# A change to a kernel

A Trainium2 kernel in raw Bass. Each change is traced through the code before it is run; then its result is given, and at the end why.

## The inputs

From the reference program:

~~~python
kernel_name = 'mk_perceiver_d2_seqx_r8_e2c65c'
~~~

The reference program's inputs, by name, type and shape:

~~~text
x: float32 [4, 128, 128]
ctx_1024: float32 [4, 2048, 128]
L0_xattn_Wq: float32 [128, 128]
L0_xattn_bq: float32 [128]
L0_xattn_Wk: float32 [128, 128]
L0_xattn_bk: float32 [128]
L0_xattn_Wv: float32 [128, 128]
L0_xattn_bv: float32 [128]
L0_xattn_Wo: float32 [128, 128]
L0_xattn_bo: float32 [128]
L0_attn_W_in: float32 [128, 512]
L0_attn_conv_w: float32 [256, 1, 4]
L0_attn_conv_b: float32 [256]
L0_attn_W_x: float32 [256, 40]
L0_attn_W_dt: float32 [8, 256]
L0_attn_b_dt: float32 [256]
L0_attn_A_log: float32 [256, 16]
L0_attn_D: float32 [256]
L0_attn_W_out: float32 [256, 128]
L0_ffn_w_gate: float32 [512, 128]
L0_ffn_w_up: float32 [512, 128]
L0_ffn_w_down: float32 [128, 512]
L1_xattn_Wg: float32 [128, 128]
L1_xattn_bg: float32 [128]
L1_xattn_Wo: float32 [128, 128]
L1_xattn_bo: float32 [128]
L1_attn_w_qkv: float32 [384, 128]
L1_attn_w_proj: float32 [128, 128]
L1_attn_b_proj: float32 [128]
L1_attn_rel_bias_table: float32 [32, 16]
L1_ffn_W1: float32 [512, 128]
L1_ffn_b1: float32 [512]
L1_ffn_W2: float32 [128, 512]
L1_ffn_b2: float32 [128]
~~~

## The kernel

This version passes the check below. Parts that the changes do not touch are left out, as marked.

~~~python
from contextlib import ExitStack
import concourse.bass as bass
from concourse import mybir
ALU = mybir.AluOpType
ACT = mybir.ActivationFunctionType
F32 = mybir.dt.float32
BF16 = mybir.dt.bfloat16
AX = mybir.AxisListType.X
P = 128
NB = 4
D = 128
T = NB * P
NH, HD = 16, 8
HG = 4
NG = NH // HG
KEYS = 2048
NC = KEYS // P
# ... lines 18 to 21 left out
INNER = 512
IC = INNER // P
NDA = 4
# ... lines 25 to 31 stand in the diff
BC = 2 * NS
DBC = 3 * BC + DTR
EARLY = [("x", T), ("ident", P), ("wqT", D), ("wkT", D), ("wvT", D), ("woT", D), ("head_rows", D)]
COLS = [("bq", 1), ("bk", 1), ("bv", 1), ("head_mask", HG), ("conv_w", DH * CONV), ("conv_b", DH), ("b_dt", DH), ("d_skip", DH),
# ... lines 36 to 40 left out
def places(fields):
    at, out = 0, {}
    for name, width in fields:
        out[name] = (at, at + width)
        at += width
    return out, at
def two_layers(nc, early, cols, late, rows, ctx_T, ctx, out):
    st = ExitStack()
    with st:
        def sb(name, shape, dt=F32):
            return st.enter_context(nc.sbuf_tensor(name, shape, dt))
# ... lines 52 to 68 left out
        ident = E("ident")
        ctx_T_sb = sb("ctx_T_sb", [P, NB, NC, P])
# ... lines 71 to 74 left out
        X = [E("x").rearrange("p (b d) -> p b d", b=NB)]
        X += [sb(f"x{i}", [P, NB, D])[:, :, :] for i in range(1, 7)]
        xb = sb("xb", [P, NB, D])
        stats = sb("stats", [P, NB, 6])
        mv = sb("mv", [P, NB, 2])
        lnv = sb("lnv", [P, NB])
        rstd = sb("rstd", [P, NB])
        xn = sb("xn", [P, NB, D])
        xn_T = sb("xn_T", [P, T])
        ones = sb("ones", [P, P])
        eps_col = sb("eps_col", [P, 1])
        round_col = sb("round_col", [P, 1])
        ident_b = sb("ident_b", [P, P], BF16)
        one_hot_b = sb("one_hot_b", [P, BC], BF16)
        v_T = sb("v_T", [P, P])
# ... lines 90 to 96 stand in the diff
        inv_T = sb("inv_T", [NH, P])
        o_T = sb("o_T", [P, P])
        attn_T = sb("attn_T", [P, 2, P])
        region = sb("region", [P, REGION])
        used = {}
        def turn(branch, shape, dt=F32, at=None):
            size = 1
            for n in shape:
                size *= n
            words = size if dt == F32 else size // 2
            at = used.get(branch, 0) if at is None else at
            used[branch] = at + words
            assert used[branch] <= REGION, (branch, used[branch])
            flat = region[:, at:at + words]
            if dt != F32:
                flat = flat.bitcast(dt)
            if len(shape) == 1:
                return flat
            names = "abcdef"[:len(shape)]
            return flat.rearrange(f"p ({' '.join(names)}) -> p {' '.join(names)}", **dict(zip(names, shape)))
        decay = turn("ssm", [NDA, T])
        xi = turn("ssm", [DH, NB, CONV - 1 + P])
        wz = turn("heads", [2, HG, NG, HG, HD], at=used["ssm"])
        u = turn("ssm", [DH, T])
        gate = turn("ssm", [DH, T])
        bc_parts = sb("bc_parts", [3 * BC, T], BF16)
        delta = turn("ssm", [DH, T])
        du = turn("ssm", [DH, T])
        a_neg = sb("a_neg", [P, DH, NS])
        loop_at = used["ssm"]
        conv = turn("ssm", [DH, 2, T])
        sp = turn("ssm", [DH, 3, T])
        bc_rest = turn("ssm", [T])
        dt_low = turn("ssm", [T])
        state = turn("ssm", [3, T], at=loop_at)
        c_sb = turn("ssm", [2, T])
        read = turn("ssm", [3, T])
        y1 = turn("ssm", [DH, T])
        y2 = turn("ssm", [DH, T])
# ... lines 136 to 139 left out
        q_heads = turn("heads", [HG, T], at=loop_at + 1024)
        probs_T = turn("heads", [2 * NG, HG, P])
# ... lines 142 to 151 left out
        q_rnd = turn("swiglu", [NB, D])
        xq = sb("xq", [P, NB, D], BF16)
        xq_T = sb("xq_T", [P, T], BF16)
        sw = turn("swiglu", [2, INNER])
        hid = turn("swiglu", [2, INNER])
        h_abs = sb("h_abs", [P, NB])
        h_step = sb("h_step", [P, NB])
        h_inv = sb("h_inv", [P, NB])
        h_mul = sb("h_mul", [P, NB])
        h_out = sb("h_out", [P, NB])
# ... lines 162 to 168 stand in the diff
        top_c = sb("top_c", [P, NB])
        shift = sb("shift", [P, NB])
        part_sum = sb("part_sum", [P, NB, 4])
        sums = sb("sums", [P, NB])
        inv = sb("inv", [P, NB])
        p2 = turn("gated", [2, 4, 512])
        p2_T = turn("gated", [2, 4, P])
        mix_T = turn("gated", [2, P])
        g_T = turn("gated", [T])
        rel_bias = turn("gated", [NH, P])
# ... lines 179 to 183 left out
        t1 = turn("mlp", [NB, D])
        t2 = turn("mlp", [NB, D])
        h_T = turn("mlp", [IC, T])
        h_ext = sb("h_ext", [P, 2, IC])
        h_r1 = turn("mlp", [IC, T])
# ... lines 189 to 201 stand in the diff
            g_ps g_sb g_scores c_gate_ps c_gate row_max shift p2 p2T p2T_sb mix mix_sb fin
            ext ext_ps ext_diag rng zs xq8 xq8T xq8T_sb hid_ps hid_sb h_round h_q down8""".split()
        S = {n: sem("s_" + n) for n in names}
        ctx_T_in = [sem(f"s_ctx_T_in{b}") for b in range(NB)]
        ctx_in = [sem(f"s_ctx_in{b}") for b in range(NB)]
        def done(ins, name):
            return ins.then_inc(S[name], 1)
        block = st.enter_context(nc.Block())
        @block.sync
        def _(sp_):
            sp_.dma_start(early_sb[:, :], early).then_inc(S["early_in"], 16)
# ... lines 213 to 215 left out
            for b in range(2):
                sp_.dma_start(ctx_T_sb[:, b, :, :], ctx_T[b]).then_inc(ctx_T_in[b], 16)
            sp_.dma_start(late_sb[:, :], late).then_inc(S["late_in"], 16)
            for b in range(2, NB):
                sp_.dma_start(ctx_T_sb[:, b, :, :], ctx_T[b]).then_inc(ctx_T_in[b], 16)
# ... lines 221 to 226 left out
            sp_.wait_ge(S["x_ready"], 2 * NB)
            by_query = bass.AP(bias_dram, P - 1, [[REL + 1, P], [P * (REL + 2), NH], [1, P]])
            sp_.dma_start(rel_bias[:, :, :], by_query).then_inc(S["bias_in"], 16)
            for b in range(NB):
                sp_.wait_ge(S["x_ready"], 5 * NB + b + 1)
                sp_.dma_start(out[b], X[6][:, b, :]).then_inc(S["stored"], 16)
            sp_.wait_ge(S["stored"], 16 * NB)
        @block.gpsimd
        def _(pool):
            steps = [0]
            def link(ins):
                done(ins, "pool_step")
                steps[0] += 1
                pool.wait_ge(S["pool_step"], steps[0])
            done(pool.memset(ones[:, :], 1.0), "ones_set")
            done(pool.memset(k_groups[:, :, :].rearrange("p g k -> p (g k)"), 0.0), "pads")
            link(pool.memset(wz[:, :, :, :, :, :].rearrange("p i j g k d -> p (i j g k d)"), 0.0))
# ... lines 244 to 246 left out
            def add_bias(i, name, n):
                pool.wait_ge(S["rows_in"], 16)
                if i:
                    pool.wait_ge(S["x_ready"], NB * i)
                else:
                    pool.wait_ge(S["early_in"], 16)
                done(pool.tensor_tensor(xb[:, :, :], X[i], row(name)[:, None, :].to_broadcast([P, NB, D]), ALU.add),
                     "xb_ready")
            pool.wait_ge(S["early_in"], 16)
            for i, name in enumerate(("wkT", "wvT")):
                for j in range(HG):
                    done(pool.tensor_copy(wz[:, i, j, :, j, :],
                                          E(name).rearrange("p (g k d) -> p g k d", g=NG, k=HG)[:, :, j, :]), "wz")
# ... lines 260 to 262 left out
            for i, name in enumerate(w_names):
                top_q = 1.0 if i < 3 else 127.0
                link(pool.tensor_scalar(w_tmp[:, 0, :], L(name), w_inv[:, i:i + 1], ROUND, ALU.mult, ALU.add))
                link(pool.tensor_scalar(w_tmp[:, 1, :], w_tmp[:, 0, :], -ROUND, top_q, ALU.add, ALU.min))
                done(pool.tensor_scalar(wq[i][:, :], w_tmp[:, 1, :], -top_q, None, ALU.max), "w_quant")
            for k in range(NS * DH):
# ... lines 269 to 273 left out
                done(pool.tensor_tensor(read[:, k % 3, :], state[:, k % 3, :], c_sb[:, n % 2, :], ALU.mult), "read")
# ... lines 275 to 278 left out
        def _(act):
            steps = [0]
            def link(ins):
# ... lines 282 to 294 stand in the diff
                for g in range(NG):
                    rows = slice(32 * g, 32 * g + 32)
                    ins = act.activation(k_groups[rows, g, v * P:v * P + P], bank[6][rows, 0:P], ACT.Identity,
                                         bias=C("bk")[rows, :])
# ... lines 299 to 305 stand in the diff
                        act.wait_ge(S["neg_max"], w + 1)
                        if w >= 3:
# ... lines 308 to 343 stand in the diff
                done(act.activation(xi[:, hf, :, CONV - 1:], bank[hf][:, :].rearrange("p (b t) -> p b t", b=NB),
                                    ACT.Copy), "xi_sb")
            act.wait_ge(S["res_ps"], DH)
            for hf in range(DH):
                done(act.activation(gate[:, hf, :], bank[2 + hf][:, :], ACT.Silu), "gate_sb")
            for hf in range(DH):
                act.wait_ge(S["conv"], hf + 1)
                done(act.activation(u[:, hf, :], conv[:, hf, 1, :], ACT.Silu, bias=C("conv_b", hf)), "u")
            act.preload_act_table_set("natural_log_exp_and_others")
            act.wait_ge(S["dbc_ps"], 1)
            done(act.activation(dt_low[96:96 + DTR, :], bank[6][96:96 + DTR, :], ACT.Copy), "dt_sb")
            done(act.activation(bc_parts[:, :], bank[6][0:3 * BC, :], ACT.Copy), "bc_hi")
            for hf in range(DH):
                act.wait_ge(S["dt_ps"], hf + 1)
                done(act.activation(sp[:, hf, 0, :], bank[4 + hf][:, :], ACT.Identity, bias=C("b_dt", hf)), "sp_z")
                act.wait_ge(S["sp_z"], hf + 1)
                link(act.activation(sp[:, hf, 1, :], sp[:, hf, 0, :], ACT.Abs))
                link(act.activation(sp[:, hf, 2, :], sp[:, hf, 1, :], ACT.Exp, scale=-1.0))
                done(act.activation(sp[:, hf, 1, :], sp[:, hf, 2, :], ACT.Ln, bias=1.0), "sp_exp")
            act.wait_ge(S["delta"], DH)
            act.wait_ge(S["a_neg"], 1)
            for k in range(NS * DH):
                n, hf = k // DH, k % DH
                if hf == 0:
# ... lines 368 to 370 left out
                    done(act.activation(c_sb[:, n % 2, :], bank[2 + n % 2][:, :], ACT.Copy), "c_sb")
                if k >= NDA:
                    act.wait_ge(S["state"], k - NDA + 1)
# ... lines 374 to 380 stand in the diff
            act.wait_ge(S["q_gate"], 1)
            for b in range(NB + 1):
                if b < NB:
# ... lines 384 to 386 left out
                    done(act.activation(sw[:, b % 2, :], bank[1 + b % 2][:, :], ACT.Silu, scale=q_gate[:, b:b + 1]),
                         "silu")
                if b >= 1:
                    c = b - 1
                    act.wait_ge(S["hqT"], c + 1)
                    if c >= 2:
                        act.wait_ge(S["down"], c - 1)
# ... lines 394 to 401 stand in the diff
                act.wait_ge(S["shift"], b + 1)
                for g in range(4):
                    if b >= 2:
                        act.wait_ge(S["p2T"], 4 * (b - 2) + g + 1)
                    done(act.activation(p2[:, b % 2, g, :], bank[g][:, :], ACT.Exp, bias=shift[:, b:b + 1],
                                        accum_out=part_sum[:, b, g:g + 1]), "p2")
                act.wait_ge(S["mix"], 4 * (b + 1))
# ... lines 409 to 423 stand in the diff
            act.wait_ge(S["zs"], 1)
            for c in range(IC):
                act.wait_ge(S["hid_ps"], c + 1)
                done(act.activation(h_T[:, c, :], bank[c][:, :], ACT.Gelu, scale=zs[:, 0, 5:6],
                                    bias=C("b1", c)), "hid_sb")
            act.wait_ge(S["zs"], 2)
            for c in range(IC):
                done(act.activation(h_r1[:, c, :], h_T[:, c, :], ACT.Identity, scale=zs[:, 1, 1:2], bias=round_col[:, :]),
                     "h_round")
        @block.vector
        def _(dve):
            steps = [0]
            def link(ins):
# ... lines 437 to 456 stand in the diff
                    ins = dve.tensor_copy(v_heads[:, b, j, :, j, :], src[:, :, j, :])
                return ins
            def keys_values(v):
                dve.wait_ge(S["v_tok_ps"], v + 1)
                done(place_values(v, bank[6][:, 2 * P:3 * P]), "v_sb")
            def weight_steps():
                dve.wait_ge(S["late_in"], 16)
                for i, name in enumerate(w_names):
                    done(dve.tensor_reduce(w_red[:, i:i + 1], L(name), AX, ALU.add if i < 3 else ALU.max,
# ... lines 466 to 469 left out
                link(dve.tensor_scalar(w_scale[:, 0:3], bank[6][:, 0:3], 1.0 / (INNER * D), 1e-5, ALU.mult, ALU.max))
                done(dve.tensor_scalar(w_diag[:, :], ident[0:2, 0:2], w_pair[:, 0:1], None, ALU.mult), "w_diag")
                dve.wait_ge(S["w_all"], 1)
                link(dve.tensor_scalar(w_scale[:, 3:5], bank[6][:, 8:10], INV127, 1e-8, ALU.mult, ALU.max))
                done(dve.reciprocal(w_inv[:, :], w_scale[:, :]), "w_scaled")
            def queries(ph, b):
                dve.wait_ge(S["q_ps"], ph + 1)
                dve.wait_ge(S["cols_in"], 16)
                cols = slice(b * P, b * P + P)
                for j in range(HG):
                    if ph == 0:
                        ins = dve.tensor_scalar(q_heads[:, j, cols], bank[5][:, cols], C("bq"), C("head_mask", j),
                                                ALU.add, ALU.mult)
                    else:
                        ins = dve.tensor_scalar(q_heads[:, j, cols], bank[5][:, cols], C("head_mask", j), None,
                                                ALU.mult)
# ... lines 486 to 506 stand in the diff
                        dve.wait_ge(S["scores"], w + 1)
                        src = bank[t % 3][:, :].rearrange("p (h k) -> p h k", h=HG)
                        if ph == 0:
                            if w >= 4:
                                dve.wait_ge(S["probs"], w - 3)
                            done(dve.tensor_reduce(neg_max[:, w % 4, :], src, AX, ALU.max, negate=True), "neg_max")
                        else:
# ... lines 514 to 526 stand in the diff
                        dve.wait_ge(S["kv_ps"], NB + 2)
                        done(place_values(t - 1, bank[7][:, (t - 1) * P:t * P]), "v_sb")
                    if 0 <= t - 2 < 4 * NB:
                        w = ph * 16 + t - 2
                        dve.wait_ge(S["probs_T_ps"], w + 1)
                        if w // NG >= 2:
                            dve.wait_ge(S["pv"], w // NG - 1)
                        done(dve.tensor_copy(probs_T[:, w % (2 * NG)].rearrange("p h k -> p (h k)"),
                                             bank[3 + w % 2][:, :]), "probs_T_sb")
                    if t % NG == 0 and 4 <= t <= 4 * NB:
                        v = ph * NB + (t - 4) // NG
                        dve.wait_ge(S["probs"], 4 * v + 4)
                        if v >= 2:
                            dve.wait_ge(S["invT_ps"], v - 1)
                        done(dve.reciprocal(inv_sum[:, v % 2, :], row_sum[:, v % 2, :]), "inv_sum")
                    if t % NG == 1 and 5 <= t <= 4 * NB + 1:
                        v = ph * NB + (t - 5) // NG
                        dve.wait_ge(S["invT_ps"], v + 1)
                        if v >= 1:
                            dve.wait_ge(S["spread_ps"], v)
                        done(dve.tensor_copy(inv_T[:, :], bank[7][0:NH, 0:P]), "invT_sb")
                    if ph == 0 and t % NG == 3 and t // NG + 1 < NB:
                        keys_values(t // NG + 1)
                    if ph == 0 and t == 3 * NG + 2:
                        weight_steps()
            def range_of_all(i, pair):
                dve.wait_ge(S["ext_ps"], 2 * i + 1)
                link(dve.tensor_reduce(ext_row[:, i:i + 1], bank[7][0:2, 384:512], AX, ALU.max))
                done(dve.tensor_scalar(ext_diag[:, i, :], ident[0:2, 0:2], ext_row[:, i:i + 1], None, ALU.mult), "ext_diag")
                dve.wait_ge(S["ext_ps"], 2 * i + 2)
                link(dve.tensor_copy(rng[:, i, :], bank[7][:, 256:258]))
            def affine_scale(i, w):
                z = zs[:, i, :]
                link(dve.tensor_tensor(z[:, 6:7], rng[:, i, 0:1], rng[:, i, 1:2], ALU.add))
                link(dve.tensor_scalar(z[:, 0:1], z[:, 6:7], INV255, 1e-8, ALU.mult, ALU.max))
                link(dve.reciprocal(z[:, 1:2], z[:, 0:1]))
                link(dve.tensor_tensor(z[:, 5:6], z[:, 0:1], w_scale[:, w:w + 1], ALU.mult))
                link(dve.tensor_scalar(z[:, 7:8], rng[:, i, 1:2], z[:, 1:2], ROUND, ALU.mult, ALU.add))
                link(dve.tensor_scalar(z[:, 6:7], z[:, 7:8], -ROUND, -128.0, ALU.add, ALU.add))
                link(dve.tensor_scalar(z[:, 2:3], z[:, 6:7], -128.0, 127.0, ALU.max, ALU.min))
                link(dve.tensor_scalar(z[:, 3:4], z[:, 2:3], -1.0, ROUND - 128.0, ALU.mult, ALU.add))
                done(dve.tensor_scalar(z[:, 4:5], z[:, 2:3], -1.0, ROUND + 127.0, ALU.mult, ALU.add), "zs")
                dve.wait_ge(S["zs"], i + 1)
# ... lines 570 to 581 stand in the diff
                acc = [conv[:, hf, j, :].rearrange("p (b t) -> p b t", b=NB) for j in range(2)]
                link(dve.tensor_scalar(acc[0], taps[0], C("conv_w", hf * CONV), None, ALU.mult))
                link(dve.scalar_tensor_tensor(acc[1], taps[1], C("conv_w", hf * CONV + 1), acc[0], ALU.mult, ALU.add))
                link(dve.scalar_tensor_tensor(acc[0], taps[2], C("conv_w", hf * CONV + 2), acc[1], ALU.mult, ALU.add))
                done(dve.scalar_tensor_tensor(acc[1], taps[3], C("conv_w", hf * CONV + 3), acc[0], ALU.mult, ALU.add),
                     "conv")
            dve.wait_ge(S["bc_hi"], 1)
            for lo_row in (BC, 2 * BC):
                rest = bank[6] if lo_row == BC else bc_rest
                rows3 = [(BC, 2 * BC), (2 * BC, 3 * BC)] if lo_row == BC else [(2 * BC, 3 * BC)]
                for r0, r1 in rows3:
                    link(dve.tensor_tensor(bc_rest[r0:r1, :], rest[r0:r1, :], bc_parts[r0:r1, :], ALU.subtract))
                    link(dve.tensor_copy(bc_parts[r0:r1, :], bc_rest[r0:r1, :]))
            done(dve.tensor_copy(bc_rest[0:BC, 0:1], bc_rest[BC:2 * BC, 0:1]), "bc_parts")
            for hf in range(DH):
# ... lines 597 to 599 left out
                done(dve.tensor_tensor(delta[:, hf, :], du[:, hf, :], sp[:, hf, 1, :], ALU.add), "delta")
            dve.wait_ge(S["delta"], DH)
            dve.wait_ge(S["u"], DH)
            for hf in range(DH):
                link(dve.tensor_tensor(du[:, hf, :], delta[:, hf, :], u[:, hf, :], ALU.mult))
            for k in range(NS * DH):
# ... lines 606 to 610 left out
                done(dve.tensor_tensor(drive[:, :], du[:, hf, :], bank[n % 2][:, :], ALU.mult), "drive")
# ... lines 612 to 615 left out
                done(dve.tensor_tensor_scan(state[:, k % 3, :], decay[:, k % NDA, :], drive[:, :], 0.0,
                                            ALU.mult, ALU.add), "state")
            dve.wait_ge(S["gate_sb"], DH)
            for hf in range(DH):
                dve.wait_ge(S["y"], DH * (NS - 1) + hf + 1)
                link(dve.scalar_tensor_tensor(y1[:, hf, :], u[:, hf, :], C("d_skip", hf), bank[6 + hf][:, :],
                                              ALU.mult, ALU.add))
                done(dve.tensor_tensor(y2[:, hf, :], y1[:, hf, :], gate[:, hf, :], ALU.mult), "y2")
            for b in range(NB):
                dve.wait_ge(S["out_ps"], b + 1)
                done(dve.tensor_tensor(X[2][:, b, :], bank[b][:, 0:P], X[1][:, b, :], ALU.add), "x_ready")
            layer_norm(2)
            dve.wait_ge(S["xn"], 3 * NB)
            link(dve.tensor_reduce(q_abs[:, :], xn[:, :, :], AX, ALU.max, apply_absolute_value=True))
            link(dve.tensor_scalar(q_step[:, :], q_abs[:, :], 1e-5, None, ALU.max))
            link(dve.reciprocal(q_inv[:, :], q_step[:, :]))
            link(dve.tensor_scalar(q_mul[:, :], q_inv[:, :], 127.0, None, ALU.mult))
            for b in range(NB):
                link(dve.tensor_scalar(q_rnd[:, b, :], xn[:, b, :], q_mul[:, b:b + 1], ROUND, ALU.mult, ALU.add))
            done(dve.tensor_scalar(xq[:, :, :], q_rnd[:, :, :], -ROUND, None, ALU.add), "xq")
            dve.wait_ge(S["w_scaled"], 1)
            done(dve.tensor_scalar(q_gate[:, :], q_step[:, :], w_scale[:, 0:1], INV127, ALU.mult, ALU.mult), "q_gate")
            link(dve.tensor_scalar(q_up[:, :], q_step[:, :], w_scale[:, 1:2], INV127, ALU.mult, ALU.mult))
            for b in range(NB):
# ... lines 640 to 642 left out
                done(dve.scalar_tensor_tensor(hid[:, r, :], bank[3 + r][:, :], q_up[:, b:b + 1], sw[:, r, :],
                                              ALU.mult, ALU.mult), "hid")
# ... lines 645 to 648 left out
                link(dve.tensor_scalar(h_mul[:, b:b + 1], h_inv[:, b:b + 1], 127.0, None, ALU.mult))
                link(dve.tensor_scalar(h_rnd[:, r, :], hid[:, r, :], h_mul[:, b:b + 1], ROUND, ALU.mult, ALU.add))
                if b >= 2:
                    dve.wait_ge(S["hqT"], b - 1)
                done(dve.tensor_scalar(hq[:, r, :], h_rnd[:, r, :], -ROUND, None, ALU.add), "hq")
                link(dve.tensor_scalar(h_out[:, b:b + 1], h_step[:, b:b + 1], w_scale[:, 2:3], INV127,
                                       ALU.mult, ALU.mult))
                if b >= 1:
                    dve.wait_ge(S["down"], b)
                    done(dve.scalar_tensor_tensor(X[3][:, b - 1, :], bank[0 if b % 2 else 7][:, 0:D],
                                                  h_out[:, b - 1:b], X[2][:, b - 1, :], ALU.mult, ALU.add), "x_ready")
            dve.wait_ge(S["down"], NB)
            done(dve.scalar_tensor_tensor(X[3][:, NB - 1, :], bank[7][:, 0:D],
                                          h_out[:, NB - 1:NB], X[2][:, NB - 1, :], ALU.mult, ALU.add), "x_ready")
            layer_norm(3)
# ... lines 664 to 666 left out
            def maxima(b):
# ... lines 668 to 672 left out
                link(dve.tensor_tensor(top_c[:, b:b + 1], top[:, b:b + 1], c_gate[:, b:b + 1], ALU.add))
                done(dve.tensor_tensor(shift[:, b:b + 1], c_gate[:, b:b + 1], top_c[:, b:b + 1], ALU.subtract), "shift")
            def finish_gated(b):
                dve.wait_ge(S["p2"], 4 * b + 4)
                link(dve.tensor_reduce(sums[:, b:b + 1], part_sum[:, b, :], AX, ALU.add))
# ... lines 678 to 680 left out
                done(dve.scalar_tensor_tensor(X[4][:, b, :], bank[7][:, 128 + (b % 2) * P:256 + (b % 2) * P],
                                              inv[:, b:b + 1], xb[:, b, :], ALU.mult, ALU.add), "x_ready")
# ... lines 683 to 690 left out
                if b + 1 < NB:
                    maxima(b + 1)
                finish_gated(b)
# ... lines 694 to 700 stand in the diff
            done(dve.tensor_reduce(ext[:, 0, 1:2], flat, AX, ALU.min, negate=True), "ext")
            range_of_all(0, ext)
            affine_scale(0, 3)
            link(dve.tensor_scalar(t1[:, :, :], xn[:, :, :], zs[:, 0, 1:2], ROUND, ALU.mult, ALU.add))
            link(dve.tensor_scalar(t2[:, :, :], t1[:, :, :], zs[:, 0, 3:4], zs[:, 0, 4:5], ALU.max, ALU.min))
            done(dve.tensor_scalar(xq[:, :, :], t2[:, :, :], -ROUND, None, ALU.add), "xq8")
# ... lines 707 to 713 left out
            for c in range(IC):
                dve.wait_ge(S["h_round"], c + 1)
                link(dve.tensor_scalar(h_r2[:, c % 2, :], h_r1[:, c, :], zs[:, 1, 3:4], zs[:, 1, 4:5], ALU.max, ALU.min))
                done(dve.tensor_scalar(h_q[:, c, :], h_r2[:, c % 2, :], -ROUND, None, ALU.add), "h_q")
            dve.wait_ge(S["xb_ready"], 4)
            for b in range(NB):
                dve.wait_ge(S["down8"], b + 1)
                done(dve.scalar_tensor_tensor(X[6][:, b, :], bank[4 + b][:, 0:D], zs[:, 1, 5:6], xb[:, b, :],
                                              ALU.mult, ALU.add), "x_ready")
        @block.tensor
# ... lines 724 to 746 stand in the diff
                done(pe.transpose(bank[6][:, 2 * P:3 * P], v_T[:, :], ident), "v_tok_ps")
            def weight_steps():
                pe.wait_ge(S["late_in"], 16)
                pe.wait_ge(S["ones_set"], 2)
                pe.wait_ge(S["w_red"], 5)
                mm(bank[6][:, 0:3], ones[:, :], w_red[:, 0:3])
                pe.transpose(bank[6][0:2, P:2 * P], w_red[:, 3:5], ident)
                done(mm(bank[6][0:NH, 2 * P:4 * P], L("bias_table")[0:NBUCKET, :], L("bias_hot")[0:NBUCKET, :]), "bias_vec")
                pe.wait_ge(S["w_diag"], 1)
# ... lines 756 to 774 stand in the diff
                        w = ph * 16 + t - 2
                        pe.wait_ge(S["probs"], w + 1)
                        if w >= 2:
                            pe.wait_ge(S["probs_T_sb"], w - 1)
                        for j in range(HG):
                            ins = pe.transpose(bank[3 + w % 2][:, j * P:j * P + P], probs[:, w % 3, j, :], ident)
                        done(ins, "probs_T_ps")
                    if t % NG == 1 and 5 <= t <= 4 * NB + 1:
                        b = (t - 5) // NG
                        v = ph * NB + b
                        pe.wait_ge(S["inv_sum"], v + 1)
                        if b >= 1:
                            pe.wait_ge(S["x_ready"], (0 if ph == 0 else 4 * NB) + b)
# ... lines 788 to 794 stand in the diff
                        pe.wait_ge(S["v_sb"], v + 1)
# ... lines 796 to 801 stand in the diff
                                         v_heads[:, b, j, g].rearrange("p k d -> p (k d)"),
                                         probs_T[:, (4 * v + g) % (2 * NG), j, :], j == 0, j == HG - 1)
# ... lines 804 to 823 stand in the diff
                done(mm(bank[2 + hf][:, :], L("w_in")[:, (2 + hf) * P:(3 + hf) * P], xn_T[:, :]), "res_ps")
            for hf in range(DH):
                pe.wait_ge(S["u"], hf + 1)
                ins = mm(bank[6][0:DBC, :], L("w_x")[:, hf * DBC:(hf + 1) * DBC], u[:, hf, :], hf == 0, hf == DH - 1)
            done(ins, "dbc_ps")
            pe.wait_ge(S["dt_sb"], 1)
            for hf in range(DH):
                done(mm(bank[4 + hf][:, :], L("w_dt")[96:96 + DTR, hf * P:hf * P + P], dt_low[96:96 + DTR, :]), "dt_ps")
            pe.wait_ge(S["bc_parts"], 1)
            pe.wait_ge(S["consts"], 2)
            def spread(n):
# ... lines 835 to 838 left out
                done(mm(bank[n % 2][:, :], one_hot_b[0:3 * BC, n:n + 1].to_broadcast([3 * BC, P]), bc_parts[:, :]),
# ... lines 840 to 842 left out
                done(mm(bank[2 + n % 2][:, :], one_hot_b[0:3 * BC, NS + n:NS + n + 1].to_broadcast([3 * BC, P]),
# ... lines 844 to 846 left out
            for k in range(NS * DH):
                n, hf = k // DH, k % DH
                pe.wait_ge(S["read"], k + 1)
                done(mm(bank[6 + hf][:, :], ident, read[:, k % 3, :], n == 0, n == NS - 1), "y")
# ... lines 851 to 853 left out
            for b in range(NB):
                for hf in range(DH):
                    ins = mm(bank[b][:, 0:P], y2[:, hf, b * P:b * P + P],
# ... lines 857 to 865 left out
            def down(b):
                pe.wait_ge(S["hqT_sb"], b + 1)
                if b >= 2:
                    pe.wait_ge(S["x_ready"], 2 * NB + b - 1)
                for c in range(IC):
                    ins = mm(bank[7 if b % 2 else 0][:, 0:D], hq_T[:, b % 2, c, :], wq[2][:, c * P:c * P + P],
                             c == 0, c == IC - 1)
                done(ins, "down")
            def gate_up(b):
                if b >= 2:
                    pe.wait_ge(S["silu"], b - 1)
                done(mm(bank[1 + b % 2][:, :], xq_T[:, b * P:b * P + P], wq[0][:, :]), "gate_ps")
                if b >= 2:
                    pe.wait_ge(S["hid"], b - 1)
                done(mm(bank[3 + b % 2][:, :], xq_T[:, b * P:b * P + P], wq[1][:, :]), "up_ps")
            gate_up(0)
            gate_up(1)
            for b in range(NB):
# ... lines 884 to 887 left out
                for c in range(IC):
                    ins = pe.transpose(turned_h[:, c * P:c * P + P], hq[:, b % 2, c * P:c * P + P], ident_b[:, :])
                done(ins, "hqT")
# ... lines 891 to 897 stand in the diff
            done(ins, "c_gate_ps")
            pe.wait_ge(S["g_sb"], 1)
            def gated_scores(b, g):
                if b >= 1:
                    pe.wait_ge(S["p2"], 4 * (b - 1) + g + 1)
                done(mm(bank[g][:, :], g_T[:, b * P:b * P + P],
                        ctx_T_sb[:, b, 4 * g:4 * g + 4, :].rearrange("p c k -> p (c k)")), "g_scores")
            def mix(b, g):
# ... lines 906 to 910 left out
                for c in range(4):
                    ins = mm(bank[6][:, (b % 2) * P:(b % 2) * P + P], ctx_sb[:, b, 4 * g + c, :], p2_T[:, w % 2, c, :],
# ... lines 913 to 916 left out
            for b in range(NB):
                for g in range(4):
# ... lines 919 to 922 left out
                    for c in range(4):
                        ins = pe.transpose(bank[4 + w % 2][:, c * P:c * P + P], p2[:, b % 2, g, c * P:c * P + P], ident)
# ... lines 925 to 930 left out
                pe.wait_ge(S["mix_sb"], b + 1)
                if b >= 1:
                    pe.wait_ge(S["x_ready"], 3 * NB + b)
# ... lines 934 to 940 stand in the diff
                ins = mm(bank[7][:, b * P:b * P + P], xn_T[:, b * P:b * P + P], L("wqkvT")[:, 2 * D:3 * D])
            done(ins, "kv_ps")
            attention(1)
            def extremes(i):
                pe.wait_ge(S["ext"], i + 1)
                done(pe.transpose(bank[7][0:2, 384:512], ext[:, i, :], ident), "ext_ps")
                pe.wait_ge(S["ext_diag"], i + 1)
                done(mm(bank[7][:, 256:258], ones[0:2, :], ext_diag[:, i, :]), "ext_ps")
# ... lines 949 to 954 left out
            for c in range(IC):
                done(mm(bank[c][:, :], wq[3][:, c * P:c * P + P], xq_T[:, :]), "hid_ps")
            extremes(1)
            pe.wait_ge(S["h_q"], IC)
            for b in range(NB):
                for c in range(IC):
                    ins = mm(bank[4 + b][:, 0:D], h_q[:, c, b * P:b * P + P], wq[4][:, c * P:c * P + P],
# ... lines 962 to 975 left out
def packed(inputs):
    import numpy as np
    a = {k: np.asarray(v) for k, v in inputs.items()}
    def rows_of(m, at=0):
        out = np.zeros((P, m.shape[1]), np.float32)
        out[at:at + m.shape[0]] = m
# ... lines 982 to 986 left out
    head_mask = np.zeros((P, HG), np.float32)
    one_hot = np.zeros((P, BC), np.float32)
    for p in range(P):
        head_mask[p, p // HD % HG] = HD ** -0.5
# ... lines 991 to 997 left out
    early = {"x": a["x"].transpose(1, 0, 2).reshape(P, T), "ident": np.eye(P, dtype=np.float32),
# ... lines 999 to 1011 left out
    return {
        "early": np.ascontiguousarray(np.concatenate([early[n] for n, _ in EARLY], 1)),
        "cols": np.ascontiguousarray(np.concatenate([cols[n] for n, _ in COLS], 1)),
# ... lines 1015 to 1029 left out
~~~

## The check

Each version is built for the chip and then run in the instruction-level simulator with its race detector on. The run must end, and the outputs must be finite and agree with the reference within bounds. A version can fail by a data race, a semaphore race, a deadlock, NaN or inf, wrong values, a read of memory that it has not written, or a refusal by the build. The simulator fills memory that was never written with NaN and refuses most reads of bytes that still belong to an earlier tile.

## Change 1, to the kernel above

~~~diff
--- before.py
+++ after.py
@@ -25,7 +25,7 @@
 NBUCKET = 32
 EPS = 1e-5
 REGION = 14400
-LOWEST = -3.4e38
+HIGHEST = 3.4e38
 ROUND = 12582912.0
 INV255 = 1.0 / 255.0
 INV127 = 1.0 / 127.0
@@ -90,7 +90,6 @@
         k_groups = sb("k_groups", [P, NG, T])
         v_heads = sb("v_heads", [P, NB, HG, NG, HG, HD])
         neg_max = sb("neg_max", [P, 4, HG])
-        top4 = sb("top4", [P, HG])
         probs = sb("probs", [P, 3, HG, P])
         row_sum = sb("row_sum", [P, 2, NH])
         inv_sum = sb("inv_sum", [P, 2, NH])
@@ -162,7 +161,7 @@
         h_rnd = turn("swiglu", [2, INNER])
         hq = turn("swiglu", [2, INNER], BF16)
         hq_T = turn("swiglu", [2, IC, P], BF16)
-        biased = turn("self", [3, HG, P])
+        neg_biased = turn("self", [3, HG, P])
         c_gate = sb("c_gate", [P, NB])
         row_max = sb("row_max", [P, NB, 4])
         top = sb("top", [P, NB])
@@ -189,13 +188,15 @@
         h_r2 = turn("mlp", [2, T])
         h_q = turn("mlp", [IC, T], BF16)
         bank = [st.enter_context(nc.psum_tensor(f"bank{i}", [P, 512], F32)) for i in range(8)]
+        def turned_xn(n, b):
+            return bank[5][:, P:2 * P] if n == 1 else bank[7 - b % 2 * 4][:, b * P:b * P + P]
         names = """early_in cols_in late_in rows_in bias_out bias_in stored
             consts ones_set act_step dve_step pool_step
             w_red w_diag w_all w_scaled w_quant
             bias_vec bias_sb
             ln_mv ln_rstd xn xnT xnT_sb x_ready xb_ready
             q_ps q_heads wz kv_ps k_sb vT_sb v_tok_ps v_sb
-            scores biased neg_max probs probs_T_ps probs_T_sb pv inv_sum invT_ps invT_sb spread_ps o_sb attn proj
+            scores neg_max probs probs_T_ps probs_T_sb pv inv_sum invT_ps invT_sb spread_ps o_sb attn proj
             xi_ps xi_sb conv u res_ps gate_sb dbc_ps bc_hi bc_rest bc_parts dt_sb dt_ps sp_z sp_exp delta du a_neg pads
             b_ps c_ps c_sb decay drive state read y y2 out_ps
             xq q_gate xqT xqT_sb gate_ps up_ps silu hid hq hqT hqT_sb down
@@ -282,13 +283,13 @@
                 done(ins, "act_step")
                 steps[0] += 1
                 act.wait_ge(S["act_step"], steps[0])
-            def rsqrt_var(i):
-                act.wait_ge(S["ln_mv"], NB * (i + 1))
-                link(act.activation(lnv[:, :], mv[:, :, 1], ACT.Ln, bias=eps_col[:, :]))
-                done(act.activation(rstd[:, :], lnv[:, :], ACT.Exp, scale=-0.5), "ln_rstd")
-            def copy_xn_T(n):
-                act.wait_ge(S["xnT"], n + 1)
-                done(act.activation(xn_T[:, :], bank[7][:, :], ACT.Copy), "xnT_sb")
+            def rsqrt_var(i, b):
+                act.wait_ge(S["ln_mv"], NB * i + b + 1)
+                link(act.activation(lnv[:, b:b + 1], mv[:, b, 1:2], ACT.Ln, bias=eps_col[:, :]))
+                done(act.activation(rstd[:, b:b + 1], lnv[:, b:b + 1], ACT.Exp, scale=-0.5), "ln_rstd")
+            def copy_xn_T(n, b):
+                act.wait_ge(S["xnT"], NB * n + b + 1)
+                done(act.activation(xn_T[:, b * P:b * P + P], turned_xn(n, b), ACT.Copy), "xnT_sb")
             def keys_values(v):
                 act.wait_ge(S["kv_ps"], v + 1)
                 act.wait_ge(S["pads"], 1)
@@ -299,7 +300,7 @@
                 done(ins, "k_sb")
                 done(act.activation(v_T[:, :], bank[6][:, P:2 * P], ACT.Identity, bias=C("bv")), "vT_sb")
             def attention(ph):
-                for t in range(4 * NB + 6):
+                for t in range(4 * NB + 9):
                     if t < 4 * NB:
                         w = ph * 16 + t
                         v, g = w // NG, t % NG
@@ -308,36 +309,40 @@
                             act.wait_ge(S["probs_T_ps"], w - 2)
                         if g == 0 and v >= 2:
                             act.wait_ge(S["inv_sum"], v - 1)
-                        src = bank[t % 3][:, :].rearrange("p (h k) -> p h k", h=HG) if ph == 0 else biased[:, t % 3]
+                        src = bank[t % 3][:, :].rearrange("p (h k) -> p h k", h=HG) if ph == 0 else neg_biased[:, t % 3]
                         for j in range(HG):
                             h = HG * g + j
                             ins = act.activation(probs[:, w % 3, j, :], src[:, j, :], ACT.Exp,
-                                                 bias=neg_max[:, w % 4, j:j + 1],
+                                                 bias=neg_max[:, w % 4, j:j + 1], scale=1.0 if ph == 0 else -1.0,
                                                  accum_out=row_sum[:, v % 2, h:h + 1])
                         done(ins, "probs")
                     if ph == 0 and t % NG == 2 and t // NG + 1 < NB:
                         keys_values(t // NG + 1)
-                    if t >= 6 and t % NG == 2:
+                    if t % NG == 2 and 6 <= t <= 4 * NB + 2:
                         v = ph * NB + (t - 6) // NG
                         act.wait_ge(S["pv"], v + 1)
                         if v >= 1:
                             act.wait_ge(S["attn"], v)
                         done(act.activation(o_T[:, :], bank[5][:, 0:P], ACT.Copy), "o_sb")
+                    if t >= 10 and t % NG == 2:
+                        rsqrt_var(1 if ph == 0 else 5, (t - 10) // NG)
+                    if ph == 0 and t >= 12 and t % NG == 0:
+                        copy_xn_T(1, (t - 12) // NG)
             act.preload_act_table_set("natural_log_exp_and_others")
             act.wait_ge(S["cols_in"], 16)
             done(act.activation(one_hot_b[:, :], C("one_hot", 0, BC), ACT.Copy), "consts")
             act.wait_ge(S["early_in"], 16)
             done(act.activation(ident_b[:, :], ident, ACT.Copy), "consts")
             act.wait_ge(S["ones_set"], 2)
-            rsqrt_var(0)
-            copy_xn_T(0)
+            for b in range(NB):
+                rsqrt_var(0, b)
+            for b in range(NB):
+                copy_xn_T(0, b)
             keys_values(0)
             attention(0)
             link(act.activation(sp[:, 0, 0, 0:DH * NS], C("a_log", 0, DH * NS), ACT.Exp))
             done(act.activation(a_neg[:, :, :].rearrange("p a n -> p (a n)"), sp[:, 0, 0, 0:DH * NS], ACT.Copy,
                                 scale=-1.0), "a_neg")
-            rsqrt_var(1)
-            copy_xn_T(1)
             act.wait_ge(S["pads"], 4)
             for hf in range(DH):
                 act.wait_ge(S["xi_ps"], hf + 1)
@@ -374,7 +379,8 @@
                 dst = decay[:, k % NDA, :].rearrange("p (b t) -> p b t", b=NB)[:, :, 1:]
                 src = delta[:, hf, :].rearrange("p (b t) -> p b t", b=NB)[:, :, 1:]
                 done(act.activation(dst, src, ACT.Exp, scale=a_neg[:, hf, n:n + 1]), "decay")
-            rsqrt_var(2)
+            for b in range(NB):
+                rsqrt_var(2, b)
             act.preload_act_table_set("silu_and_others")
             act.wait_ge(S["xqT"], 1)
             done(act.activation(xq_T[:, :], bank[7][:, 0:256].bitcast(BF16), ACT.Copy), "xqT_sb")
@@ -394,8 +400,10 @@
                     done(act.activation(hq_T[:, c % 2].rearrange("p c t -> p (c t)"),
                                         bank[5 + c % 2][:, 0:256].bitcast(BF16), ACT.Copy), "hqT_sb")
             act.preload_act_table_set("natural_log_exp_and_others")
-            rsqrt_var(3)
-            copy_xn_T(2)
+            for b in range(NB):
+                rsqrt_var(3, b)
+            for b in range(NB):
+                copy_xn_T(2, b)
             act.wait_ge(S["g_ps"], 1)
             done(act.activation(g_T[:, :], bank[6][:, :], ACT.Copy), "g_sb")
             for b in range(NB):
@@ -409,15 +417,16 @@
                 if b >= 2:
                     act.wait_ge(S["fin"], b - 1)
                 done(act.activation(mix_T[:, b % 2, :], bank[6][:, (b % 2) * P:(b % 2) * P + P], ACT.Copy), "mix_sb")
-            rsqrt_var(4)
-            copy_xn_T(3)
+            for b in range(NB):
+                rsqrt_var(4, b)
+            for b in range(NB):
+                copy_xn_T(3, b)
             act.wait_ge(S["kv_ps"], NB + 1)
             for g in range(NG):
                 rows = slice(32 * g, 32 * g + 32)
                 ins = act.activation(k_groups[rows, g, :], bank[6][rows, :], ACT.Copy)
             done(ins, "k_sb")
             attention(1)
-            rsqrt_var(5)
             act.preload_act_table_set("gelu_and_others")
             act.wait_ge(S["xq8T"], 1)
             done(act.activation(xq_T[:, :], bank[7][:, 0:256].bitcast(BF16), ACT.Copy), "xq8T_sb")
@@ -437,20 +446,20 @@
                 done(ins, "dve_step")
                 steps[0] += 1
                 dve.wait_ge(S["dve_step"], steps[0])
+            def moments(i, b):
+                if i:
+                    dve.wait_ge(S["x_ready"], NB * (i - 1) + b + 1)
+                link(dve.bn_stats(stats[:, b, :], X[i][:, b, :]))
+                done(dve.bn_aggr(mv[:, b, :], stats[:, b, :]), "ln_mv")
+            def normed(i, b):
+                dve.wait_ge(S["ln_rstd"], NB * i + b + 1)
+                done(dve.tensor_scalar(xn[:, b, :], X[i][:, b, :], mv[:, b, 0:1], rstd[:, b:b + 1],
+                                       ALU.subtract, ALU.mult), "xn")
             def layer_norm(i):
-                if i:
-                    dve.wait_ge(S["x_ready"], NB * i)
-                else:
-                    dve.wait_ge(S["early_in"], 16)
                 for b in range(NB):
-                    link(dve.bn_stats(stats[:, b, :], X[i][:, b, :]))
+                    moments(i, b)
                 for b in range(NB):
-                    done(dve.bn_aggr(mv[:, b, :], stats[:, b, :]), "ln_mv")
-                dve.wait_ge(S["ln_mv"], NB * (i + 1))
-                dve.wait_ge(S["ln_rstd"], i + 1)
-                for b in range(NB):
-                    done(dve.tensor_scalar(xn[:, b, :], X[i][:, b, :], mv[:, b, 0:1], rstd[:, b:b + 1],
-                                           ALU.subtract, ALU.mult), "xn")
+                    normed(i, b)
             def place_values(b, src):
                 src = src.rearrange("p (g j d) -> p g j d", g=NG, j=HG)
                 for j in range(HG):
@@ -486,21 +495,24 @@
                 done(ins, "q_heads")
             def attention(ph):
                 i_out = 1 if ph == 0 else 5
-                for t in range(4 * NB + 6):
-                    if t >= 7 and t % NG == 3:
+                for t in range(4 * NB + 9):
+                    if t % NG == 3 and 7 <= t <= 4 * NB + 3:
                         v = ph * NB + (t - 7) // NG
                         dve.wait_ge(S["o_sb"], v + 1)
                         dve.wait_ge(S["spread_ps"], v + 1)
                         if v >= 2:
                             dve.wait_ge(S["proj"], v - 1)
                         done(dve.tensor_tensor(attn_T[:, v % 2, :], o_T[:, :], bank[7][:, P:2 * P], ALU.mult), "attn")
-                    if t >= 9 and t % NG == 1:
+                    if t % NG == 1 and 9 <= t <= 4 * NB + 5:
                         b = (t - 9) // NG
                         v = ph * NB + b
                         dve.wait_ge(S["proj"], v + 1)
                         dve.wait_ge(S["xb_ready"], 1 if ph == 0 else 3)
                         done(dve.tensor_tensor(X[i_out][:, b, :], bank[7][:, 2 * P:3 * P], xb[:, b, :], ALU.add),
                              "x_ready")
+                        moments(i_out, b)
+                    if t >= 11 and t % NG == 3:
+                        normed(i_out, (t - 11) // NG)
                     if t < 4 * NB:
                         w = ph * 16 + t
                         b, g = t // NG, t % NG
@@ -514,13 +526,10 @@
                             dve.wait_ge(S["bias_in"], 16)
                             dve.wait_ge(S["probs"], w - 2)
                             for j in range(HG):
-                                ins = dve.tensor_tensor_reduce(biased[:, t % 3, j, :], src[:, j, :],
-                                                               rel_bias[:, HG * g + j, :], 1.0, LOWEST,
-                                                               ALU.add, ALU.max, top4[:, j:j + 1])
-                            done(ins, "biased")
-                            dve.wait_ge(S["biased"], t + 1)
-                            done(dve.tensor_scalar(neg_max[:, w % 4, :], top4[:, :], -1.0, None, ALU.mult), "neg_max")
-                            dve.wait_ge(S["neg_max"], w + 1)
+                                ins = dve.tensor_tensor_reduce(neg_biased[:, t % 3, j, :], src[:, j, :],
+                                                               rel_bias[:, HG * g + j, :], -1.0, HIGHEST,
+                                                               ALU.add, ALU.min, neg_max[:, w % 4, j:j + 1])
+                            done(ins, "neg_max")
                     if 1 <= t < NB:
                         queries(ph, t)
                     if ph == 1 and 1 <= t <= NB:
@@ -570,12 +579,12 @@
             done(dve.memset(eps_col[:, :], EPS), "ones_set")
             dve.wait_ge(S["ones_set"], 2)
             link(dve.memset(round_col[:, :], ROUND))
+            dve.wait_ge(S["early_in"], 16)
             layer_norm(0)
             queries(0, 0)
             dve.wait_ge(S["pads"], 2)
             keys_values(0)
             attention(0)
-            layer_norm(1)
             for hf in range(DH):
                 dve.wait_ge(S["xi_sb"], hf + 1)
                 taps = [xi[:, hf, :, j:j + P] for j in range(CONV)]
@@ -694,7 +703,6 @@
             layer_norm(4)
             queries(1, 0)
             attention(1)
-            layer_norm(5)
             dve.wait_ge(S["xn"], 6 * NB)
             flat = xn[:, :, :].rearrange("p b d -> p (b d)")
             link(dve.tensor_reduce(ext[:, 0, 0:1], flat, AX, ALU.max))
@@ -724,23 +732,29 @@
         def _(pe):
             def mm(dst, lhsT, rhs, start=True, stop=True):
                 return pe.matmul(dst, lhsT, rhs, start=start, stop=stop)
-            def turn_xn(i, n):
-                for b in range(NB):
-                    pe.wait_ge(S["xn"], NB * i + b + 1)
-                    ins = pe.transpose(bank[7][:, b * P:b * P + P], xn[:, b, :], ident)
-                done(ins, "xnT")
-                pe.wait_ge(S["xnT_sb"], n + 1)
-            def keys_values(v):
+            def turn_xn(i, n, b):
+                pe.wait_ge(S["xn"], NB * i + b + 1)
+                if n == 1:
+                    pe.wait_ge(S["o_sb"], min(b + 2, NB))
+                    if b >= 1:
+                        pe.wait_ge(S["xnT_sb"], NB * n + b)
+                elif b >= 2:
+                    pe.wait_ge(S["xnT_sb"], NB * n + b - 1)
+                done(pe.transpose(turned_xn(n, b), xn[:, b, :], ident), "xnT")
+            def keep_warm(n, at):
+                for _ in range(n):
+                    mm(bank[at][:, 0:2 * P], ones[:, :].bitcast(BF16)[:, 0:P], ones[:, :].bitcast(BF16))
+            def keys_values(v, i):
                 pe.wait_ge(ctx_T_in[v], 16)
                 if v >= 1:
                     pe.wait_ge(S["v_sb"], v)
-                for i in range(2):
-                    for j in range(HG):
-                        for g in range(NG):
-                            ins = mm(bank[6][32 * g:32 * g + 32, i * P:i * P + P],
-                                     wz[:, i, j, g].rearrange("p k d -> p (k d)"),
-                                     ctx_T_sb[:, v, HG * g + j, :], j == 0, j == HG - 1)
-                done(ins, "kv_ps")
+                for j in range(HG):
+                    for g in range(NG):
+                        ins = mm(bank[6][32 * g:32 * g + 32, i * P:i * P + P],
+                                 wz[:, i, j, g].rearrange("p k d -> p (k d)"),
+                                 ctx_T_sb[:, v, HG * g + j, :], j == 0, j == HG - 1)
+                if i == 1:
+                    done(ins, "kv_ps")
             def turn_values(v):
                 pe.wait_ge(S["k_sb"], v + 1)
                 pe.wait_ge(S["vT_sb"], v + 1)
@@ -756,19 +770,19 @@
                 done(mm(bank[6][:, 8:10], ones[0:2, :], w_diag[:, :]), "w_all")
             def attention(ph):
                 w_o = E("woT") if ph == 0 else L("w_projT")
-                for t in range(4 * NB + 6):
+                for t in range(4 * NB + 9):
                     if t < 4 * NB:
                         b, g = t // NG, t % NG
                         pe.wait_ge(S["k_sb"], b + 1 if ph == 0 else NB + 1)
                         pe.wait_ge(S["q_heads"], ph * NB + b + 1)
                         if t >= 3:
-                            pe.wait_ge(S["probs" if ph == 0 else "biased"], t - 2)
+                            pe.wait_ge(S["probs" if ph == 0 else "neg_max"], ph * 16 + t - 2)
                         for j in range(HG):
                             ins = mm(bank[t % 3][:, j * P:j * P + P],
                                      q_heads[:, j, b * P:b * P + P], k_groups[:, g, b * P:b * P + P])
                         done(ins, "scores")
-                    if ph == 0 and t % NG == 1 and t // NG + 1 < NB:
-                        keys_values(t // NG + 1)
+                    if ph == 0 and t % NG < 2 and t // NG + 1 < NB:
+                        keys_values(t // NG + 1, t % NG)
                     if ph == 0 and t % NG == 3 and t // NG + 1 < NB:
                         turn_values(t // NG + 1)
                     if 0 <= t - 2 < 4 * NB:
@@ -788,7 +802,7 @@
                         elif ph == 1:
                             pe.wait_ge(S["v_sb"], 2 * NB)
                         done(pe.transpose(bank[7][0:NH, 0:P], inv_sum[:, v % 2, :], ident), "invT_ps")
-                    if t % NG == 2 and t >= 6:
+                    if t % NG == 2 and 6 <= t <= 4 * NB + 2:
                         b = (t - 6) // NG
                         v = ph * NB + b
                         pe.wait_ge(S["probs_T_sb"], 4 * v + 4)
@@ -796,6 +810,8 @@
                         pe.wait_ge(S["q_heads"], (ph + 1) * NB)
                         if v >= 1:
                             pe.wait_ge(S["o_sb"], v)
+                        if ph == 0 and b >= 2:
+                            pe.wait_ge(S["xnT_sb"], NB + b - 1)
                         for j in range(HG):
                             for g in range(NG):
                                 ins = mm(bank[5][32 * g:32 * g + 32, 0:P],
@@ -804,20 +820,26 @@
                         done(ins, "pv")
                         pe.wait_ge(S["invT_sb"], v + 1)
                         done(mm(bank[7][:, P:2 * P], E("head_rows")[0:NH, :], inv_T[:, :]), "spread_ps")
-                    if t % NG == 0 and t >= 8:
+                    if ph == 0 and t % NG == 0 and t >= 12:
+                        turn_xn(1, 1, (t - 12) // NG)
+                    if t % NG == 0 and 8 <= t <= 4 * NB + 4:
                         v = ph * NB + (t - 8) // NG
                         pe.wait_ge(S["attn"], v + 1)
                         done(mm(bank[7][:, 2 * P:3 * P], attn_T[:, v % 2, :], w_o), "proj")
                     if ph == 0 and t == 3 * NG + 2:
                         weight_steps()
             pe.wait_ge(S["early_in"], 16)
-            turn_xn(0, 0)
+            for b in range(NB):
+                turn_xn(0, 0, b)
+            pe.wait_ge(S["xnT_sb"], NB)
             done(mm(bank[5][:, :], E("wqT"), xn_T[:, :]), "q_ps")
+            keep_warm(16, 4)
             pe.wait_ge(S["wz"], 2 * HG)
-            keys_values(0)
+            keys_values(0, 0)
+            keys_values(0, 1)
             turn_values(0)
             attention(0)
-            turn_xn(1, 1)
+            pe.wait_ge(S["xnT_sb"], 2 * NB)
             for hf in range(DH):
                 done(mm(bank[hf][:, :], L("w_in")[:, hf * P:hf * P + P], xn_T[:, :]), "xi_ps")
             for hf in range(DH):
@@ -891,7 +913,9 @@
                 if b + 2 < NB:
                     gate_up(b + 2)
                 down(b)
-            turn_xn(3, 2)
+            for b in range(NB):
+                turn_xn(3, 2, b)
+            pe.wait_ge(S["xnT_sb"], 3 * NB)
             done(mm(bank[6][:, :], L("wgT"), xn_T[:, :]), "g_ps")
             for b in range(NB):
                 ins = mm(bank[7][:, b:b + 1], xn_T[:, b * P:b * P + P], C("bg"))
@@ -934,7 +958,9 @@
                 else:
                     pe.wait_ge(S["c_gate"], 1)
                 done(mm(bank[7][:, 128 + (b % 2) * P:256 + (b % 2) * P], mix_T[:, b % 2, :], L("wo1")), "fin")
-            turn_xn(4, 3)
+            for b in range(NB):
+                turn_xn(4, 3, b)
+            pe.wait_ge(S["xnT_sb"], 4 * NB)
             done(mm(bank[5][:, :], L("wqkvT")[:, 0:D], xn_T[:, :]), "q_ps")
             done(mm(bank[6][:, :], L("wqkvT")[:, D:2 * D], xn_T[:, :]), "kv_ps")
             for b in range(NB):
~~~

### Trace

1. Inventory, in diff order.
 - Constants: `LOWEST` becomes `HIGHEST`.
 - Buffers: `top4` goes, `biased` becomes `neg_biased` with the same shape `[3, HG, P]`. `turned_xn` maps n=1 to bank 5 columns 128:256, else bank 7 (even b) or bank 3 (odd b). Semaphore `biased` goes.
 - ACT: `rsqrt_var` and `copy_xn_T` become per block. The attention loop grows to 25 trips, with rsqrt at t=10,14,18,22 and, in phase 0, copies at t=12,16,20,24. Probs take scale -1 in phase 1.
 - DVE: `moments`/`normed` split; both layer norms after attention move into the loop; the reduction writes `neg_max` directly.
 - PE: `turn_xn` per block, `keep_warm` on bank 4, `keys_values` in two halves, new waits before pv.

2. New counts. `ln_mv`, `ln_rstd`, `xn`, `xnT` and `xnT_sb` each now move NB per layer or turn. `rsqrt_var(i, b)` waits `NB * i + b + 1`, `normed` waits `ln_rstd` at the same value, and `copy_xn_T(n, b)` waits `xnT` at `NB * n + b + 1`. The four PE barriers are `xnT_sb` 4, 8, 12 and 16 for n=0..3. Turns use i=0,1,3,4, and `xn` is counted over all six layers, so i=3 waits 13..16. Consistent.

3. Loop edges over t=0..24. DVE: attn t=7,11,15,19; `x_ready` and `moments` t=9,13,17,21; `normed` t=11,15,19,23. PE: pv 6..18, proj 8..20, turn 12..24. Each gives b=0..3. The old tail ran to t=21, and the added upper bounds stop a fifth attn, proj or pv.

4. Is there a cycle in phase 0? First block: PE t=8 proj 0 → DVE t=9 `x_ready`=1, then `ln_mv`=5 → ACT t=10 (after probs(10)), `ln_rstd`=5 → DVE t=11, `xn`=5 → PE t=12 transpose → ACT t=12 copy. Middle, b=2: the PE turn at t=20 precedes proj v=3 at t=20, but it needs `xn` 7 from DVE t=19, ACT t=18, DVE t=17 and proj v=2 at PE t=16. Last, b=3: PE t=24 ← DVE t=23 ← ACT t=22 ← DVE t=21 ← PE t=20. DVE t=11 also waits for `o_sb` 2 from ACT t=10, whose pv is PE t=10 and needs only `probs_T_sb` 8 from DVE t=9. Every edge goes to an earlier trip, or an earlier point of the same one.

5. Can bank 5 collide? The Trainium skill's PSUM page says two engines on one bank and quadrant collide even at disjoint columns, so columns 0:128 and 128:256 do not protect each other. Turn b waits `o_sb` at `min(b + 2, NB)`: at t=12 that is 2, covering pv 0 and 1, the latest issued. The next pv (t=14, b=2) waits `xnT_sb` at `NB + b - 1` = 5, so copy 0 is finished. At t=16 the turn needs `o_sb` 3 and `xnT_sb` 5; at t=18 pv needs 6; at t=20 `o_sb` 4 and `xnT_sb` 6; at t=24, 4 and 7. DVE's reads of bank 5 in `queries` are closed by pv's `q_heads` wait of 4. No PE write meets an ACT read here.

6. Banks 3 and 7 for n=0,2,3. b=2 reuses bank 7 after `xnT_sb` `NB * n + 1`, and b=3 reuses bank 3 after `NB * n + 2`. For n=2, bank 3 last held up_ps, read by DVE for `hid` before `layer_norm(3)`, hence before `xn` 13. For n=3, bank 3 held gated scores; ACT's p2 reads precede the mix and `fin` that X[4] needs. Later users wait the full count. Clear.

7. `xn_T` and `xn` reuse. ACT overwrites `xn_T` from t=12 after `xnT` 5, which follows the q_ps matmul on PE; the tensor-engine page states that matmuls finish in program order. DVE rewrites `xn` at t=11, long after ACT's `xnT` waits for turn 0. The `mv` read by `normed` is covered by `ln_rstd`, itself after `ln_mv`. `rstd` column b is rewritten only after a later `ln_mv`, behind DVE's FIFO-earlier read.

8. `keep_warm`: is `ones` written first? PE does not wait on `ones_set` there. It does wait `xnT_sb` 4, and ACT waits `ones_set` 2 before any rsqrt, so the pool memset is ordered transitively. The bf16 view is [P, 256]: zeros and 1.0, finite. Output is 256 fp32 columns of bank 4, one bank; the next writer is PE's own transposes at w=1. Nobody reads the product.

9. Split `keys_values`. At t=0, v=1, half 0 writes bank 6 after `v_sb` 1, hence after the ACT copies and DVE read of v=0. At t=4 it needs `v_sb` 2 from DVE t=3, whose `v_tok_ps` is PE t=3. Each half completes its accumulation j=0..3 per quadrant before the other's start, so cleared bits hurt nothing. `kv_ps` rises only after half 1. ACT reads at t=2.

10. Phase 1 reduction. `-1.0, HIGHEST, ALU.add, ALU.min` gives -(s+bias) and its minimum, which is -max, provided the scale acts on the sum; the skill does not state this operand's position. ACT then forms exp(s + bias - max). 3.4e38 is below FLT_MAX. Slot w%4 was last read at w-4; the `probs` wait of w-2 covers w-3. The same wait frees slot t%3. Scores at t=3 wait `neg_max` 17, which is w=16 finished: bank 0's reader. `neg_max` still rises once per w, after the fourth reduction.

11. Removed block after `attention(0)`. PE waits `xnT_sb` 8 before xi_ps, so ACT's probs reads of banks 0-2 are done; DVE's bank 3 copies are behind pv's `probs_T_sb` 16. The `sp` write by ACT comes after all its phase 0 waits. `xn` 24 still guards the final reductions. Whether omitted lines name `LOWEST` or `top4` cannot be seen.

12. Weighing. No fault followed from any step. The riskiest new access is the transposed block sharing bank 5 with pv, closed by `pe.wait_ge(S["o_sb"], min(b + 2, NB))` and `pe.wait_ge(S["xnT_sb"], NB + b - 1)`. The residue is the scale's meaning in step 10. A pass is expected.

Verdict before the run: it passes the check (chance of passing: 85 in 100).

### Result

The version passed the check.

## Why change 1 passed

A near version deadlocked:

~~~text
DeadlockException: Deadlock detected!
simulate(): machine quiescent with 24 timeline(s) still parked — deadlock:
  core 0 I-101: parked on SemWait { wait: SyncWait { sync_type: semaphore, id: 115, ant_name: Some("s_w_scaled"), wait_mode: sem_ge_imm, wait_value: Some(1), wait_reg: None }, receive_overhead_ns: 35 }
  core 0 I-1032: parked on SemWait { wait: SyncWait { sync_type: semaphore, id: 146, ant_name: Some("s_proj"), wait_mode: sem_ge_imm, wait_value: Some(2), wait_reg: None }, receive_overhead_ns: 11 }
[cut]
~~~

From that version to this one:

~~~diff
--- before.py
+++ after.py
@@ -736,5 +736,5 @@
                 pe.wait_ge(S["xn"], NB * i + b + 1)
                 if n == 1:
-                    pe.wait_ge(S["o_sb"], min(b + 3, NB))
+                    pe.wait_ge(S["o_sb"], min(b + 2, NB))
                     if b >= 1:
                         pe.wait_ge(S["xnT_sb"], NB * n + b)
~~~

The riskiest place is the transposed block in bank 5 columns 128:256, beside pv's columns 0:128. The code's PE order bounds the wait on both sides. `turn_xn(1, 1, b)` is issued at t=12+4b, ahead of the same trip's proj. By t=12 PE has issued pv at t=6 and t=10 only, so `o_sb` can reach 2.

`pe.wait_ge(S["o_sb"], min(b + 2, NB))` asks for exactly 2. ACT has then read both pv results before PE writes the bank; the Trainium skill's PSUM page says disjoint columns of one bank and quadrant still collide between two engines. The opposite direction is held by `pe.wait_ge(S["xnT_sb"], NB + b - 1)` before a later pv.

The near version's `min(b + 3, NB)` asks for 3 at t=12. The third `o_sb` needs the pv of t=14, which stands behind that wait on PE's own queue. The proj of t=12, the second, is never issued. That fits I-1032, parked on `s_proj` at 2, likely DVE's `dve.wait_ge(S["proj"], v + 1)` at t=13. I-101, on `s_w_scaled`, is likely downstream: PE's `weight_steps` at t=14 is never reached. The message is cut before any wait on `o_sb`, so the pairs are inferred from the code.

On a chip. No chip run of this version is shown, and a pass in the simulator leaves that open.

The trace in hindsight. Step 5 decided it: at t=12 a wait of 2 covers "pv 0 and 1, the latest issued", so the wait is both reachable and sufficient.

Step 4 is false where pv at t=10 "needs only `probs_T_sb` 8": it also waits for `q_heads` 4, `o_sb` 1 and `v_sb` 2. Those come from DVE by t=3, ACT at t=6 and DVE by t=3, so the absence of a cycle stands.

The pass settles, for the simulator, step 10's doubt about where the -1.0 acts in the reduction, and step 11's doubt whether left-out lines still name `LOWEST` or `top4`. The other counts recompute as written.

To carry over. When a per-block step moves into a software-pipelined loop and waits on its engine's own earlier output through another engine, check that the awaited count covers every use already issued and none issued later on that same queue.
